# A change to a kernel

A Trainium2 kernel in raw Bass. Each change is traced through the code before it is run; then its result is given, and at the end why.

## The inputs

From the reference program:

~~~python
kernel_name = 'mk_macaron_d1_jaxref_r4_24a286'
~~~

The reference program's inputs, by name, type and shape:

~~~text
L0_attn_x: float32 [2, 2048, 256]
L0_attn_Wq: float32 [256, 256]
L0_attn_bq: float32 [256]
L0_attn_Wk: float32 [256, 256]
L0_attn_bk: float32 [256]
L0_attn_Wv: float32 [256, 256]
L0_attn_bv: float32 [256]
L0_attn_Wo: float32 [256, 256]
L0_attn_bo: float32 [256]
L0_ffn_gate_w: float32 [16, 256]
L0_ffn_Wg: float32 [16, 512, 256]
L0_ffn_Wu: float32 [16, 512, 256]
L0_ffn_Wd: float32 [16, 256, 512]
L0_ffn_Ws_g: float32 [512, 256]
L0_ffn_Ws_u: float32 [512, 256]
L0_ffn_Ws_d: float32 [256, 512]
~~~

## The kernel

This version passes the check below. Parts that the changes do not touch are left out, as marked.

~~~python
from contextlib import ExitStack
import numpy as np
B, S, D = 2, 2048, 256
N = B * S
P = 128
NT = N // P
TPB = S // P
NQ = NT // 4
E, F = 16, 512
CAP = S * 2 // E
H, HD = 16, 16
VW = HD + 1
DC = D // P
FC = F // P
ROW = D + E
WQ = 16
EPS = 1e-5
SAFE_NORMS = 14000.0
XQ_AT = 100 * 1024
EARLY = 2
# ... lines 21 to 26 stand in the diff
TURNED = 16
NBITS = 30
ROWS_RING = 4
def by_quad_of(a):
    return a.rearrange("(q t p) d -> q p t d", t=4, p=P)
def nc_at(nc):
    return nc.sbuf_base + -nc.sbuf_base % 32
class Signal:
    def __init__(self, sem, by):
        self.sem, self.by, self.base, self.total = sem, by, 0, 0
# ... lines 37 to 39 left out
    def done(self, ins):
        self.part(ins, self.by)
# ... lines 42 to 44 left out
    def at(self, n):
        return self.sem, self.base + int(n * self.by)
# ... lines 47 to 49 left out
class Steps:
    def __init__(self, sem, names):
        self.sem, self.names, self.K = sem, names, len(names)
        self.at = {n: k for k, n in enumerate(names)}
        assert len(self.at) == self.K
# ... lines 55 to 63 left out
    def done(self, ins, name):
        assert self.names[self.next] == name, (self.names[self.next], name)
        self.next = (self.next + 1) % self.K
        ins.then_inc(self.sem, 1)
    def skip(self, eng, i, names):
# ... lines 69 to 72 left out
        for n in names:
            assert self.names[self.next] == n, (self.names[self.next], n)
# ... lines 75 to 87 left out
        self.mode, self.S, self.V, self.P, self.free = None, 0, 0, 0, 0
        self.exps, self.scored, self.valued, self.masked = [], [], [], []
        self.ended, self.begin = {}, None
        self.before, self.step = None, None
# ... lines 92 to 96 left out
        o.mode, o.S, o.V, o.P, o.free = self.mode, self.S, self.V, self.P, self.free
        o.exps, o.scored, o.valued, o.masked = list(self.exps), list(self.scored), list(self.valued), list(self.masked)
        o.ended = dict(self.ended)
        o.before, o.step = self, step
        return o
class Planner:
    EXP, EXP_ENDS, SCORED, VALUED, FREED = 0.905, 1.03, 0.21, 0.1, 0.08
    DRAIN, KEYS, SCORES, ROWS, VALUES, PIECE = 0.114, 0.12, 0.213, 0.026, 0.427, 0.78
    COPY, ADD, MASK, MASK_IN, MASK_OUT = 3.0, 1.5, 0.65, 0.1, 0.8
    WAITING, LATE, WIDTH, RUN = 0.6, 2.0, 100, 3
# ... lines 107 to 109 left out
        self.NU, self.NI = len(frees), len(source)
# ... lines 111 to 124 left out
        u, at = o.S, o.pe
# ... lines 126 to 142 left out
        at = max(o.pe, o.exps[self.source[i]] + self.FREED)
# ... lines 144 to 159 left out
    def piece(self, o):
# ... lines 161 to 170 left out
        n.pe, n.mode, n.P, n.free = max(o.pe + self.DRAIN, o.bank[j % 2]) + self.PIECE, "P", k + 1, w
# ... lines 172 to 175 left out
    def plan(self):
# ... lines 177 to 180 left out
        for w in range(self.NU - self.ring):
            reached = {}
            for o in level:
                o = self.scores(o)
                for _ in range(self.RUN + 1):
                    if o is None:
                        break
                    for c in (o, self.piece(o)):
                        if c is not None:
                            late = c.act + self.EXP * (w + 4 - len(c.exps)) + self.WAITING * self.waiting(c)
# ... lines 191 to 214 left out
        while o.before is not None:
            steps.append(o.step)
# ... lines 217 to 223 left out
class Program:
# ... lines 225 to 242 left out
    def region(self, st, name, size):
        at = self.nc.sbuf_base + -self.nc.sbuf_base % 32
        st.sb(name, [P, size // 4])
        assert self.nc.sbuf_base == at + size
        return lambda n_, shape, dt, off=0: self.nc.alloc_sbuf_tensor_at(
            f"{name}_{n_}_{self.nc.next_id()}", shape, dt, offset=at + off)
    def settle(self, eng):
        eng.sem_inc(self.settled, 1)
    def scope(self):
# ... lines 252 to 254 left out
        st.sb = lambda name, shape, dt=self.f32: st.enter_context(nc.sbuf_tensor(tag + name, shape, dt))
        st.ps = lambda name, shape, dt=self.f32: st.enter_context(nc.psum_tensor(tag + name, shape, dt))
        st.sem = lambda name: st.enter_context(nc.semaphore(tag + name))
# ... lines 258 to 269 left out
    def load_constants(self, st):
        nc, ALU = self.nc, self.ALU
        self.ident = st.sb("ident", [P, P])
# ... lines 273 to 285 left out
        self.powers = st.sb("powers", [P, NBITS])
        self.gate = st.sb("gate", [P, DC, 7 * 2 * E], self.f32r)
        self.eps = st.sb("eps", [P, 1])
        self.token_of = st.sb("token_of", [P, TPB, E], self.f16)
        self.lead = st.sb("lead", [P, 2, 4])
# ... lines 291 to 296 stand in the diff
        self.lead_x = [nc.alloc_sbuf_tensor_at(f"lead_x{q}", [P, 4, D], self.f32, offset=self.stage_at + LEAD_AT + 2 * DC * 3 * D * 4 + q * 4 * D * 4)
                       for q in range(2)]
        self.qkv_raw = nc.alloc_sbuf_tensor_at("qkv_raw", [P, DC, 3 * D], self.f32, offset=QKV_AT)
        with self.scope() as t, nc.Block() as blk:
            raw, gate = t.sb("raw", [P, 2 * P]), t.sb("gate_raw", [P, DC, E])
            s_in, s_id, s_gate, s_cast = self.own.sem("in"), self.own.sem("ident_in"), self.own.sem("gate_in"), self.own.sem("cast")
            @blk.sync
            def _(sp):
# ... lines 305 to 307 left out
                sp.dma_start(self.ident[:, :], self.ins["c_ident"]).then_inc(s_id, 16)
# ... lines 309 to 316 left out
            def _(dve):
# ... lines 318 to 330 left out
                for tt in range(TPB):
                    dve.tensor_scalar(self.token_of[:, tt, :], self.place.to_broadcast([P, E]), float(tt * P), None, ALU.add)
                dve.wait_ge(s_cast, 2)
                dve.tensor_tensor(self.gate[:, :, at + E:at + 2 * E], gate[:, :, :], self.gate[:, :, at:at + E].bitcast(self.f32),
                                  ALU.subtract).then_inc(s_cast, 1)
                dve.wait_ge(s_cast, 3)
    def ffn(self, x, out, first=0, ready=0, lead=False):
        nc, ALU, ACT, AX, bass = self.nc, self.ALU, self.ACT, self.AX, self.bass
        f32, f32r, bf16 = self.f32, self.f32r, self.bf16
        J, NI, W = NQ, NQ + E, 4 * P
        KN = 6
        with self.scope() as t, nc.Block() as blk:
            KB = 1024
            region = lambda name, size: self.region(t, name, size)
            base = nc.sbuf_base + -nc.sbuf_base % 32
# ... lines 346 to 357 stand in the diff
            xq_all = hidden_at("xq", [P, J, 4, D], f32)
            gl, hf = t.sb("gl", [P, 2, W]), t.sb("hf", [P, 2, W])
            eo = t.sb("eo", [P, 2, 4, D])
            xr = t.sb("xr", [P, 2, 4, ROW])
            wt = t.sb("wt", [P, 2, 4])
# ... lines 363 to 370 left out
            pGU = t.ps("pGU", [P, 4, W])
            pD = t.ps("pD", [P, 2, 2, D])
            pX, pC = t.ps("pX", [P, W]), t.ps("pC", [P, W])
# ... lines 374 to 376 left out
            lgT = spare[:, 1, NT * E:NT * E + W]
            pL = lambda b: pD[:, b, :, :].rearrange("p r d -> p (r d)")
            by_tile = lambda b: (pX, pC)[b][:, :].rearrange("p (t h e) -> p t e h", h=2, e=E)
            pT = lambda q, c: pGU[:, 2 * (q % 2) + c, :]
# ... lines 381 to 383 left out
            ring = lambda q: (q - ready + AHEAD if ready else q) % KN
            kept = [sum(ring(q) == k for q in range(ready, J)) for k in range(KN)]
            def xq(q):
                return held(q) if ready else (self.first_x if q < first else xq_all)[:, q, :, :]
            def xn(q):
                if q < ready:
                    return self.xn_ahead[:, q, :, :] if q < AHEAD else held(q)
                return xn_all[:, ring(q), :, :]
            def row(q, j, cols):
                if q == APART and q < ready:
# ... lines 394 to 409 left out
            s_LT, s_L, s_turned, s_T, s_G, s_U, s_D, s_tot, s_rpe = (sig("pe_" + n_) for n_ in
                ("LT", "L", "rows", "T", "G", "U", "D", "tot", "route"))
            s_std, s_xn, s_xh, s_ex, s_gelu, s_hh, s_wh = (sig("act_" + n_) for n_ in
                ("std", "xn", "xh", "ex", "gelu", "hh", "wh"))
            s_st6, s_mv, s_rstd, s_shift, s_xl, s_soft, s_rowed, s_mul, s_hl, s_ev, s_wl, s_wt, s_dif, s_cnt, s_v, s_go, s_hot, s_idx = (
# ... lines 415 to 622 left out
            def _(t_):
                def turn_x(q):
                    if q >= ready:
                        t_.wait_ge(*s_xn.at(q - ready + 1))
                    elif q < AHEAD:
                        t_.wait_ge(*self.s_ahead.at(q + 1))
                    else:
                        t_.wait_ge(*self.s_norm.at(q + 1))
                    s_xh.wait(t_, 2 * (q - 1))
                    s_xl.wait(t_, 2 * (q - 1))
# ... lines 633 to 636 left out
                def logits(q):
                    t_.wait_ge(*s_xl.at(2 * (q + 1)))
                    b, r = q // 4, q % 4
                    for c in range(DC):
                        for h in range(2):
                            m = t_.matmul(pL(b), self.gate[:, c, (3 - r) * 2 * E:(3 - r) * 2 * E + P], XT[h][:, q, c, :],
                                          start=(r, c, h) == (0, 0, 0), stop=(r, c, h) == (3, DC - 1, 1))
                    s_L.done(m)
                def turn_logits(b):
                    t_.wait_ge(*s_lgT.at(b + 1))
                    for j in range(4):
                        m = t_.transpose((pX, pC)[b][:, j * P:(j + 1) * P], lgT[:, j * P:(j + 1) * P], self.ident[:, :])
# ... lines 649 to 657 left out
                def gu(s, f, hook={}):
                    i = s - 1
                    n, k, col = 4 * i + f, slot(i), column(i)
                    if f == 0:
                        s_xl.wait(t_, 2 * max(i + 1, J))
# ... lines 663 to 666 left out
                    for w, (ps, user, by) in enumerate(((pG, s_gelu, s_G), (pU, s_mul, s_U))):
                        user.wait(t_, n - 1)
                        for c in range(DC):
                            cols = slice(f * P, (f + 1) * P)
                            m = self.product3(t_, ps(f % 2), weight(k, w, 0)[:, c, cols], weight(k, w, 1)[:, c, cols],
                                              XT[0][:, col, c, :], XT[1][:, col, c, :], c == 0, c == DC - 1)
# ... lines 673 to 711 left out
                def turn(item, c):
                    if c == 0:
                        s_rows[item % 2].wait(t_, (item - J) // 2 + 1)
                    if item > J:
                        s_xl.wait(t_, 2 * (item - 1) + c + 1)
                    for q in range(4):
# ... lines 718 to 724 stand in the diff
                    if q == J - 1:
                        turn_logits(0)
                for s in range(1, J + 1):
                    gu(s, 0, {(0, 1): "a"} if s > 1 else {(0, 0): "l"})
                    gu(s, 1, {(0, 1): "b"} if s > 1 else {})
                    if s == 1:
                        t_.wait_ge(*s_soft.at(B))
                        for j in range(4):
                            m = t_.transpose(pX[:, j * P:(j + 1) * P], scores[:, j, :, :, :].rearrange("p b t e -> p (b t e)"),
                                             self.ident[:, :])
# ... lines 735 to 766 left out
            def _(a):
                def deviation(q):
                    n = q - ready
                    a.wait_ge(*s_mv.at(n + 1))
                    s_rstd.wait(a, n - 1)
                    s_std.done(a.activation(std[:, n % 2, :], mv[:, n % 2, :, 1], ACT.Sqrt, bias=self.eps[:, :]))
                def normalize(q):
                    n = q - ready
                    a.wait_ge(*s_shift.at(n + 1))
                    if ready:
                        s_LT.wait(a, ring(q) + 1 if ring(q) < AHEAD else 0)
                    elif q >= KN:
                        s_stored[q % KN].wait(a, 1)
                        s_LT.wait(a, q - KN + 1)
                    for j in range(4):
                        m = a.activation(xn(q)[:, j, :], xq(q)[:, j, :], ACT.Identity, bias=shift[:, n % 2, j:j + 1],
                                         scale=rstd[:, n % 2, j:j + 1])
                    s_xn.done(m)
                def columns(q):
                    a.wait_ge(*s_LT.at(q + 1))
                    for c in range(DC):
                        s_xh.done(a.activation(XT[0][:, q, c, :], pT(q, c), ACT.Copy))
                def gathered(item):
                    s_U.wait(a, 4 * (item - 1))
                    for c in range(DC):
                        s_T.wait(a, 2 * (item - J) + c + 1)
                        s_xh.done(a.activation(XT[0][:, column(item), c, :], turned(c), ACT.Copy))
                def logits_out(b):
                    a.wait_ge(*s_L.at((J // B) * (b + 1)))
                    s_lg.wait(a, b)
                    s_lgT.done(a.activation(lgT, pL(b), ACT.Copy))
# ... lines 798 to 801 left out
                def hidden(s, f):
# ... lines 803 to 810 left out
                    s_hh.done(a.activation(hT[0][:, i % 2, f, :], hf[:, f % 2, :], ACT.Copy))
                def split(item, w):
                    s_raw[w].wait(a, item - J + 2)
                    if item == J:
                        a.wait_ge(*s_LT.at(J))
                        for k in range(KN):
                            s_stored[k].wait(a, kept[k])
                    elif w < 2:
                        s_U.wait(a, 4 * (item - 1))
                    else:
# ... lines 821 to 833 stand in the diff
                else:
                    deviation(0)
                    for q in range(J + 1):
                        if q < J:
                            normalize(q)
                        if q + 1 < J:
                            deviation(q + 1)
                        if q >= 1:
                            columns(q - 1)
# ... lines 843 to 850 left out
                a.wait_ge(*s_xn.at(J - ready))
# ... lines 852 to 866 left out
                if lead:
# ... lines 868 to 870 left out
                    s_wh.done(a.activation(self.lead_w[0][:, :, :], self.qkv_raw[:, :, :], ACT.Copy))
# ... lines 872 to 874 left out
            def _(v):
                def statistics(q):
                    n = q - ready
                    if not ready:
                        v.wait_ge(*s_x[q].at(1))
                    s_mv.wait(v, n - 1)
                    for j in range(4):
                        m = v.bn_stats(st6[:, n % 2, j, :], xq(q)[:, j, :])
                    s_st6.done(m)
                    v.wait_ge(*s_st6.at(n + 1))
                    s_std.wait(v, n - 1)
                    s_shift.wait(v, n - 1)
                    self.settle(v)
                    for j in range(4):
                        m = v.bn_aggr(mv[:, n % 2, j, :], st6[:, n % 2, j, :])
                    s_mv.done(m)
                def scale(q):
                    n = q - ready
                    v.wait_ge(*s_std.at(n + 1))
                    s_xn.wait(v, n - 1)
                    s_rstd.done(v.reciprocal(rstd[:, n % 2, :], std[:, n % 2, :]))
                    v.wait_ge(*s_rstd.at(n + 1))
                    s_shift.done(v.scalar_tensor_tensor(shift[:, n % 2, :], mv[:, n % 2, :, 0], -1.0, rstd[:, n % 2, :],
                                                        ALU.mult, ALU.mult))
                def low_columns(q):
                    for c in range(DC):
                        v.wait_ge(*s_xh.at(2 * q + c + 1))
                        s_xl.done(v.tensor_tensor(XT[1][:, q, c, :], pT(q, c), XT[0][:, q, c, :].bitcast(f32), ALU.subtract))
                def softmax_in(b):
                    ts = slice(b * TPB, (b + 1) * TPB)
                    v.wait_ge(*s_lg.at(b + 1))
                    link(v, v.tensor_reduce(lg[:, ts, :], by_tile(b), AX.X, ALU.add))
                    link(v, v.tensor_reduce(mx[:, ts], lg[:, ts, :], AX.X, ALU.max))
                    s_dif.done(v.tensor_tensor(dif[:, ts, :], lg[:, ts, :], mx[:, ts].unsqueeze(2).to_broadcast([P, TPB, E]),
                                               ALU.subtract))
                def softmax_out(b):
# ... lines 911 to 913 left out
                    link(v, v.tensor_reduce(mx[:, ts], ex[:, ts, :], AX.X, ALU.add))
# ... lines 915 to 924 left out
                def side(s, h):
                    n = search.get((s, h))
                    if n is not None:
# ... lines 928 to 931 left out
                        with nc.allow_low_precision(reason="counts up to 512"):
                            s_cnt.done(v.tensor_scalar(ge[:, :], rows[:, :, :].rearrange("p j k -> p (j k)"), cand[:, :].bitcast(f32),
                                                       None, ALU.is_ge, ALU.add, accum_out=cnt[:, :]))
                        if n + 1 < NBITS:
                            link(v, v.tensor_tensor(either[:, :], cand[:, :], self.bits[:, n + 1:n + 2], ALU.bitwise_or))
                    elif hooks.index((s, h)) == NBITS if (s, h) in hooks else False:
# ... lines 938 to 947 left out
                def low(s, f):
                    i = s - 1
                    v.wait_ge(*s_hh.at(4 * i + f + 1))
                    s_hl.done(v.tensor_tensor(hT[1][:, i % 2, f, :], hf[:, f % 2, :], hT[0][:, i % 2, f, :].bitcast(f32), ALU.subtract))
                def gathered(item):
                    for c in range(DC):
                        v.wait_ge(*s_xh.at(2 * item + c + 1))
                        s_xl.done(v.tensor_tensor(XT[1][:, column(item), c, :], turned(c),
                                                  XT[0][:, column(item), c, :].bitcast(f32), ALU.subtract))
                def evacuate(s, h):
# ... lines 958 to 967 left out
                    for r in range(2):
                        q = 2 * h + r
                        if d < J:
                            m = v.scalar_tensor_tensor(eo[:, k, q, :], pD[:, h, r, :], 0.5, eo[:, k, q, :], ALU.mult, ALU.add)
# ... lines 972 to 983 left out
                    s_ev.wait(v, 2 * (item - 1))
                    col = xr[:, item % 2, :, :].rearrange("p q w -> p w q")[:, D + item - J:D + item - J + 1, :]
                    s_wt.done(v.tensor_copy(wt[:, item % 2, :].unsqueeze(1), col))
                def split(item, w):
# ... lines 988 to 998 stand in the diff
                        self.s_out[k].wait(v, 2)
                    v.wait_ge(*self.s_table.at(READY + 1))
                else:
                    for q in range(J + 3):
                        if q < J:
                            statistics(q)
                        if q >= 3:
                            low_columns(q - 3)
                        if q < J:
                            scale(q)
# ... lines 1009 to 1100 left out
            def _(g):
# ... lines 1102 to 1147 left out
                for q in range(ready, J):
                    g.wait_ge(*s_xn.at(q - ready + 1))
# ... lines 1150 to 1175 left out
    def projections(self, st, x):
        nc, ALU, ACT, bass, AX = self.nc, self.ALU, self.ACT, self.bass, self.AX
        f32, f32r, bf16, sig = self.f32, self.f32r, self.bf16, self.counter
        J, W, KS = NQ, 4 * P, ROWS_RING
        with self.scope() as t, nc.Block() as blk:
# ... lines 1181 to 1211 left out
            s_std, s_xn, s_xh, s_sq, s_hi, s_ve = (sig("proj_act_" + n_) for n_ in ("std", "xn", "xh", "sq", "hi", "v"))
            s_set, s_st6, s_mv, s_rstd, s_shift, s_xl, s_turn, s_norm, s_top, s_flag = (
# ... lines 1214 to 1257 left out
            def _(t_):
                def turn(q):
                    t_.wait_ge(*s_xn.at(q + 1))
                    for c in range(DC):
                        s_xl.wait(t_, 2 * (q - 1) + c + 1)
# ... lines 1263 to 1265 left out
                def rows(n):
                    q, k = n // 4, n % 4
                    t_.wait_ge(*s_xl.at(2 * (q + 1)))
# ... lines 1269 to 1274 left out
                def first_rows():
                    cols = slice(0, P)
                    for c in range(DC):
                        t_.wait_ge(*s_xh.at(c + 1))
                        for h in range(2):
                            t_.matmul(pQ[:, 0, :], w[h][:, c, cols], xT[0][:, 0, c, :], start=(c, h) == (0, 0), stop=False)
                    for c in range(DC):
                        t_.wait_ge(*s_xl.at(c + 1))
# ... lines 1283 to 1325 left out
            def _(a):
                def deviation(q):
                    a.wait_ge(*s_mv.at(q))
                    s_rstd.wait(a, q - 2)
                    s_std.done(a.activation(std[:, q % 2, :], mv[:, q % 2, :, 1], ACT.Sqrt, bias=self.eps[:, :]))
                def normalize(q):
                    s_shift.wait(a, q)
                    s_T.wait(a, 2 * (q - 1))
                    for j in range(4):
                        m = a.activation(xn[:, q % 2, j, :], xq(q)[:, j, :], ACT.Identity, bias=shift_of(q)[:, j:j + 1],
                                         scale=rstd_of(q)[:, j:j + 1])
                        if q == 0 and j < 3:
                            s_n0.done(m)
                    s_xn.done(m)
                def columns(q):
                    s_V.wait(a, 2 * (q - 1))
                    for c in range(DC):
                        a.wait_ge(*s_T.at(2 * q + c + 1))
                        s_xh.done(a.activation(xT[0][:, q % 2, c, :], pX[:, c, :], ACT.Copy))
# ... lines 1345 to 1383 left out
            def _(v):
                def statistics(q):
                    if q == 1:
                        v.wait_ge(*s_x1.at(0))
                    else:
                        s_x[q % 3].wait(v, q // 3 + (q % 3 == 2))
                    s_mv.wait(v, q - 2)
                    for j in range(4):
                        m = v.bn_stats(st6[:, q % 2, j, :], xq(q)[:, j, :])
                    s_st6.done(m)
                    v.wait_ge(*s_st6.at(q))
                    s_std.wait(v, q - 2)
                    s_shift.wait(v, q - 2)
                    self.settle(v)
                    for j in range(4):
                        m = v.bn_aggr(mv[:, q % 2, j, :], st6[:, q % 2, j, :])
                    s_mv.done(m)
                def scale(q):
                    v.wait_ge(*s_std.at(q))
                    s_xn.wait(v, q - 1)
                    s_rstd.done(v.reciprocal(rstd[:, q % 2, :], std[:, q % 2, :]))
                    v.wait_ge(*s_rstd.at(q))
                    s_shift.done(v.scalar_tensor_tensor(shift[:, q % 2, :], mv[:, q % 2, :, 0], -1.0, rstd[:, q % 2, :],
                                                        ALU.mult, ALU.mult))
                def low_columns(q):
                    for c in range(DC):
                        v.wait_ge(*s_xh.at(2 * q + c + 1))
                        s_xl.done(v.tensor_tensor(xT[1][:, q % 2, c, :], pX[:, c, :], xT[0][:, q % 2, c, :].bitcast(f32), ALU.subtract))
                def rotate(n):
# ... lines 1413 to 1415 left out
                    if n < 4 * (S // W):
                        v.wait_ge(*(s_trig[1].at(S // W - 1) if q else s_trig[0].at(1)))
# ... lines 1418 to 1491 left out
    def exact_shift(self):
# ... lines 1493 to 1495 left out
        with self.scope() as t, nc.Block() as blk:
# ... lines 1497 to 1499 left out
            ident = t.sb("ident", [P, P], self.bf16)
            mx = t.sb("mx", [P, TPB])
            halves = t.sb("halves", [TPB, 2, P], self.f32r)
            pS = t.ps("pS", [P, S])
# ... lines 1504 to 1509 left out
            s_mask, s_ident, s_again = self.own.sem("mask"), self.own.sem("ident"), self.own.sem("again")
# ... lines 1511 to 1520 left out
            def _(sp):
                def run(sp):
                    for n in range(ROWS_RING):
                        self.s_rows[n].wait(sp, self.stored(2 * NQ, n))
# ... lines 1525 to 1548 left out
            def _(v):
                def run(v):
                    v.tensor_copy(ident[:, :], self.ident[:, :]).then_inc(s_ident, 1)
# ... lines 1552 to 1590 left out
    def load_head(self, sp, g, hh, cols, loaded):
        k, pair, base = g % 2, hh // 2, 64 * (hh % 2)
        if hh == 0:
            for n in range(ROWS_RING):
                self.s_rows[n].wait(sp, self.stored(2 * NQ // B if g < 4 else 2 * NQ, n))
# ... lines 1596 to 1603 left out
        at = 64 * (hh % 2) + 3 * HD
# ... lines 1605 to 1607 left out
    def attention(self, x, out):
        nc, ALU, ACT, bass = self.nc, self.ALU, self.ACT, self.bass
        f32, f32r, sig = self.f32, self.f32r, self.counter
# ... lines 1611 to 1615 left out
        RING = 3
        with self.scope() as t, nc.Block() as blk:
# ... lines 1618 to 1633 left out
            pS = t.ps("pS", [P, RING, 2, 512])
# ... lines 1635 to 1641 left out
            for p in range(2 * len(whole)):
                units.append(("pair", p, None))
# ... lines 1644 to 1646 left out
            NU = len(units)
# ... lines 1648 to 1654 left out
            items, known, masks = [], [], []
            for j, (g, qb) in enumerate(blocks):
# ... lines 1657 to 1659 left out
                for u, m, what, s in mine:
                    items.append((j, what, s))
                    known.append(u + 2 * m)
                    if m:
                        masks.append((u, j, what, s))
            masks.sort(key=lambda a_: (a_[0], a_[3] if a_[2] == "cut" else 0))
            mask_no = {m[1:]: n for n, m in enumerate(masks)}
            item_no = {i_: n for n, i_ in enumerate(items)}
            final = {j: max(n for n, i_ in enumerate(items) if i_[0] == j) for j in range(len(blocks))}
            first = {j: min(n for n, i_ in enumerate(items) if i_[0] == j) for j in range(len(blocks))}
# ... lines 1670 to 1673 left out
            source = [unit_of[2 * s + 1] if what == "whole" else source_of(j, s) for j, what, s in items]
            share = [1.0 if what == "whole" else (4 - s) / 4 for j, what, s in items]
            mask_of = [mask_no.get(i_) for i_ in items]
# ... lines 1677 to 1679 left out
            slot, split_at, piece_at, piece_behind = Planner(RING, source, share, mask_of, [m[0] for m in masks], frees,
                                               {n: j for j, n in first.items()}, {n: j for j, n in final.items()},
                                               pieces, [last_of(m, c) for m, c, r in pieces]).plan()
            NW = slot[-1] + 1
            late = pieces[len(piece_at):]
# ... lines 1685 to 1688 left out
            done_at = {mc[0]: w for w, mc in piece_at.items() if mc[1:] == (1, 1)}
# ... lines 1690 to 1695 left out
            heads_at = {over[g - 2] - RING: g for g in range(2, NG)}
# ... lines 1697 to 1707 left out
            table_at_of = {m: w for w, m in table_at.items()}
            bias_at = {}
            for m in range(2 * QB):
                behind = [w + 2 for w, mc in split_at.items() if mc == (m - 1, 0)]
                bias_at[quiet(max([BIASED, *behind] + ([table_at_of[m - QB] + TURNED] if m >= QB else [])), 2)] = m
            assert all(w < next(s_ for s_, mc in split_at.items() if mc == (m, 0)) for w, m in bias_at.items())
# ... lines 1714 to 1720 stand in the diff
            s_ln, self.s_norm = sig("attn_dve_ln"), sig("attn_dve_norm")
            s_ones = sig("attn_dve_ones")
            table = by_quad_of(self.table[:, 0:D])
            s_S, s_O, s_piece = (sig("attn_pe_" + n_) for n_ in ("S", "O", "piece"))
            s_exp = sig("attn_act_exp")
# ... lines 1726 to 1733 left out
            def _(sp):
# ... lines 1735 to 1748 left out
                for n in range(ROWS_RING):
                    self.s_rows[n].wait(sp, self.stored(2 * NQ, n))
                for m in range(4):
                    residual(m)
                def heads(g):
                    sp.wait_ge(*s_S.at(over[g - 2] + 1))
# ... lines 1755 to 1767 left out
                for w in range(NW):
# ... lines 1769 to 1774 left out
                    if w == ahead_at:
                        sp.wait_ge(*s_S.at(over[NG - 2] + 1))
                        for q in range(AHEAD):
                            self.s_ahead.done(sp.dma_start(self.xn_ahead[:, q, :, :], table[q]))
# ... lines 1779 to 1781 left out
            def _(t_):
# ... lines 1783 to 1787 left out
                def here(j, h):
                    g = blocks[j][0]
                    if (g, h) not in arrived:
                        arrived.add((g, h))
                        self.s_ld[g % 2][h].wait(t_, g // 2 + 1)
                    if (g, blocks[j][1]) == (0, QB // 2) and "rest" not in arrived:
                        arrived.add("rest")
                        t_.wait_ge(*self.s_rest.at(1))
                def scores(u):
                    kind, a_, b_ = units[u]
                    s_exp.wait(t_, u - RING + 1)
                    to = pS[:, u % RING, :, :]
# ... lines 1800 to 1813 left out
                    s_S.done(m)
                def values(n):
                    j, what, s = items[n]
                    g, qb = blocks[j]
                    if what == "whole":
                        kt, off, wd = whole[s][1], 0, 512
                        t_.wait_ge(*s_exp.at(unit_of[2 * s + 1] + 1))
                        from_ = lambda e: pr[:, (4 * s + e) % (4 * NR), :]
                    else:
                        kt, off, wd = 4 * qb + s, P * s, 512 - P * s
                        s_exp.wait(t_, source_of(j, s) + 1)
                        from_ = lambda e: (prs[:, j % 2, e, 0:384], prs[:, j % 2, 4 + e % 2, 256 * (e // 2):256 * (e // 2) + 256],
                                           prs[:, j % 2, e, 384:512])[s - 1]
                    if items[n] in mask_no:
                        t_.wait_ge(*s_mask.at(mask_no[items[n]] + 1))
                    if n == first[j]:
                        assert off == 0
                        s_copy.wait(t_, j - 1)
                        s_free.wait(t_, max([place[p] + 1 for p, i in piece_behind.items() if i % 2 == j % 2 and i < j], default=0))
# ... lines 1833 to 1836 left out
                    s_O.done(m)
                def project(m_, c, r):
# ... lines 1839 to 1841 left out
                    if (m_, c, r) in late:
                        t_.wait_ge(*s_exp.at(NU))
                        to = at_end(m_, c, r)
# ... lines 1845 to 1853 left out
                for u in range(RING):
                    scores(u)
                n = 0
                for w in range(NW):
                    if w + RING < NU:
                        scores(w + RING)
                    while n < len(items) and slot[n] == w:
                        values(n)
                        n += 1
# ... lines 1863 to 1868 stand in the diff
            def _(a):
                for u, (kind, a_, b_) in enumerate(units):
                    a.wait_ge(*s_S.at(u + 1))
                    if kind == "pair":
                        s = a_ // 2
                        if s >= NR:
                            s_O.wait(a, item_no[whole[s - NR][0], "whole", s - NR] + 1)
                        at = 2 * (a_ % (2 * NR))
                        to = pr[:, at:at + 2, :]
                    else:
                        if a_ >= 2:
# ... lines 1880 to 1885 stand in the diff
                    g.wait_ge(*s_exp.at(u + 1))
                    self.settle(g)
                    if what == "whole":
                        blk_ = pr[:, (4 * s) % (4 * NR):(4 * s) % (4 * NR) + 4, 0:P]
                    elif s == 2:
# ... lines 1891 to 1893 left out
                    s_mask.done(g.affine_select(out=blk_, in_=blk_, compare_op=ALU.is_ge, fill=0.0, base=0,
                                                pattern=[[0, GH], [1, P]], channel_multiplier=-1))
            @blk.vector
            def _(v):
                blocks_of = lambda a_: a_.rearrange("p (k d) -> p k d", d=2 * HD)
                flat = lambda a_: a_.rearrange("p k d -> p (k d)")
                def turn(j, part=slice(0, 512)):
                    v.wait_ge(*s_O.at(final[j] + 1))
                    s_y.wait(v, j)
                    s_copy.done(v.transpose(tO[:, part], pO[:, j % 2, part]))
                def heads_of(j, part=slice(0, 16), again=0):
                    g, qb = blocks[j]
                    c = (g % GB) // 2
                    if j == 0:
                        for k in range(ROWS_RING):
                            self.s_rows[k].wait(v, self.stored(2 * NQ, k))
# ... lines 1910 to 1917 left out
                def split(m, c, part=slice(0, 512), again=0):
# ... lines 1919 to 1926 left out
                    s_yT.done(v.tensor_scalar(yT[0][:, part], yq[:, part], bias_v[:, c:c + 1], None, ALU.add))
                    v.wait_ge(*s_yT.at(2 * k + 1 + 2 * again))
                    s_yT.done(v.scalar_tensor_tensor(yT[1][:, part], yq[:, part], bias_v[:, c:c + 1], yT[0][:, part].bitcast(f32),
                                                     ALU.add, ALU.subtract))
                def with_bias(m):
                    s_xin[m % 4].wait(v, m // 4 + 1)
                    v.wait_ge(*s_b.at(2))
                    s_xb.done(v.tensor_tensor(mine_of(m), mine_of(m), bias[:, :].unsqueeze(1).to_broadcast([P, 4, D]), ALU.add))
                def add(m, c, r):
                    v.wait_ge(*s_xb.at(m + 1))
                    if c == 1:
                        v.wait_ge(*s_free.at(place[m, 0, 1] + 1))
                    v.wait_ge(*s_piece.at(place[m, c, r] + 1))
                    two = acc[:, 4 * (m % QB) + 2 * r:4 * (m % QB) + 2 * r + 2, :]
                    from_ = at_end(m, c, r) if (m, c, r) in late else pO[:, piece_behind[m, c, r] % 2, :]
                    s_free.done(v.tensor_tensor(two, from_.rearrange("p (t d) -> p t d", d=D), two, ALU.add))
# ... lines 1943 to 1947 left out
                def statistics(m):
                    v.wait_ge(*s_free.at(place[m, 1, 1] + 1))
                    for j in range(4):
                        i = v.bn_stats(st6[:, j, :], mine_of(m)[:, j, :])
                    link(i)
                    self.settle(v)
                    for j in range(4):
                        i = v.bn_aggr(mv[:, j, :], st6[:, j, :])
                    link(i)
                def inverse_root():
                    link(v.tensor_scalar(var[:, :], mv[:, :, 1], EPS, None, ALU.add))
                    link(v.tensor_scalar(half_var[:, :], var[:, :], -0.5, None, ALU.mult))
                    link(v.tensor_scalar(seed[:, :], var[:, :].bitcast(self.i32), 1, None, ALU.logical_shift_right))
                    link(v.tensor_scalar(root[:, :].bitcast(self.i32), seed[:, :], -1.0, float(0x5f3759df), ALU.mult, ALU.add))
                    for _ in range(4):
                        link(v.tensor_tensor(square[:, :], root[:, :], root[:, :], ALU.mult))
                        link(v.tensor_tensor(square[:, :], square[:, :], half_var[:, :], ALU.mult))
                        link(v.scalar_tensor_tensor(root[:, :], square[:, :], 1.5, root[:, :], ALU.add, ALU.mult))
                    link(v.scalar_tensor_tensor(shift[:, :], mv[:, :, 0], -1.0, root[:, :], ALU.mult, ALU.mult))
                def normalize(m):
                    if m != APART:
                        s_out[m % 4].wait(v, m // 4 + 1)
                    for j in range(4):
                        i = v.tensor_scalar(rows_of(m, j), mine_of(m)[:, j, :], root[:, j:j + 1], shift[:, j:j + 1], ALU.mult, ALU.add)
                    self.s_norm.done(i)
                s_ones.done(v.memset(sk[:, 1, :, :].bitcast(f32), 1.0))
                for n in range(NW):
                    if n in stats_at:
                        statistics(stats_at[n])
                    if n in root_at:
                        inverse_root()
                    if n in norm_at:
                        normalize(norm_at[n])
                    if n == 60:
# ... lines 1982 to 1984 left out
                        s_wh.done(v.tensor_tensor(wo[1][:, :, :], raw[:, :, :], wo[0][:, :, :].bitcast(f32), ALU.subtract))
# ... lines 1986 to 1988 left out
                    if n in piece_at:
                        add(*piece_at[n])
# ... lines 1991 to 1994 left out
                for m, c in quads:
                    if (m, c, 0) in late and (m, c) != quads[-1]:
                        split(m, c)
                j = len(blocks) - 1
                for again in range(2):
                    turn(j, slice(256 * again, 256 * again + 256))
# ... lines 2001 to 2008 stand in the diff
            assert nc_at(self.nc) == self.stage_at
            self.sq_at, self.sk_at = (self.region(st, n_, 32 * 1024) for n_ in ("sq", "sk"))
            self.sq = self.sq_at("rows", [P, 2, 2, S], self.f32r)
            self.sk = self.sk_at("rows", [P, 2, 2, S], self.f32r)
            self.s_clear = sig("pool_clear")
            self.vres = st.sb("vres", [P, NT, H * VW + 16])
            self.rows_at = self.region(st, "rows", 32 * 1024)
            assert nc_at(self.nc) == self.stage_at + XQ_AT + 32 * 1024
# ... lines 2017 to 2023 left out
def build(nc, ins, out):
    prog = Program(nc, ins, out)
    with prog.scope() as st:
# ... lines 2027 to 2030 left out
        prog.ffn(prog.x2, out, ready=READY)
def layout(inputs):
    a = {k: np.asarray(v) for k, v in inputs.items()}
# ... lines 2034 to 2063 left out
def kernel(**inputs):
# ... lines 2065 to 2069 left out
    ins = {n: nc.dram_tensor(n, a.shape, mybir.dt.from_np(a.dtype), kind="ExternalInput").ap()
           for n, a in arrays.items()}
# ... lines 2072 to 2075 left out
~~~

## The check

Each version is built for the chip and then run in the instruction-level simulator with its race detector on. The run must end, and the outputs must be finite and agree with the reference within bounds. A version can fail by a data race, a semaphore race, a deadlock, NaN or inf, wrong values, a read of memory that it has not written, or a refusal by the build. The simulator fills memory that was never written with NaN and refuses most reads of bytes that still belong to an earlier tile.

## Change 1, to the kernel above

~~~diff
--- before.py
+++ after.py
@@ -21,6 +21,8 @@
 WARM = 128
 LEAD_AT = 16 * 1024
 QKV_AT = 216 * 1024
+COLUMNS_AT = (32 * 1024, 64 * 1024)
+TURNED_EARLY = 2
 AHEAD, READY, APART = 4, 7, 6
 LOADS = 30
 BIASED = 62
@@ -291,6 +293,8 @@
         self.settled = st.sem("settled")
         self.stage_at = nc.sbuf_base + -nc.sbuf_base % 32
         self.first_x = nc.alloc_sbuf_tensor_at("first_x", [P, EARLY, 4, D], self.f32, offset=self.stage_at + XQ_AT)
+        self.columns = [nc.alloc_sbuf_tensor_at(f"columns_ahead{h}", [P, NQ, DC, 4 * P], self.f32r, offset=self.stage_at + COLUMNS_AT[h])
+                        for h in range(2)]
         self.xn_ahead = nc.alloc_sbuf_tensor_at("xn_ahead", [P, AHEAD, 4, D], self.f32, offset=self.stage_at)
         self.lead_w = [nc.alloc_sbuf_tensor_at(f"lead_w{h}", [P, DC, 3 * D], self.f32r, offset=self.stage_at + LEAD_AT + h * DC * 3 * D * 4)
                        for h in range(2)]
@@ -346,12 +350,13 @@
             assert base == self.stage_at
             weights_at = [region("weights0", 24 * KB)]
             raw = [t.sb("raw_g", [P, DC, F]), t.sb("raw_u", [P, DC, F])]
+            assert nc.sbuf_base == base + COLUMNS_AT[0] and COLUMNS_AT[1] == COLUMNS_AT[0] + 32 * KB
             columns_at = [region(f"columns{h}", 32 * KB) for h in range(2)]
             raw.append(t.sb("raw_d", [P, FC, D]))
             assert nc.sbuf_base == base + XQ_AT
             hidden_at = region("hidden", 32 * KB)
             weights_at.append(region("weights1", 24 * KB))
-            XT = [columns_at[h]("XT", [P, J, DC, W], f32r) for h in range(2)]
+            XT = [self.columns[h][:, :, :, :] for h in range(2)]
             wts = [weights_at[k]("wts", [P, 6, DC * F], f32r) for k in range(2)]
             xn_all = weights_at[0]("xn", [P, KN, 4, D], f32)
             hT = [hidden_at(f"hT{h}", [P, 2, FC, W], f32r, 16 * KB * h) for h in range(2)]
@@ -718,7 +723,7 @@
                         m = t_.transpose(turned(c)[:, q * P:(q + 1) * P], xr[:, item % 2, q, c * P:(c + 1) * P], self.ident[:, :])
                     s_T.done(m)
                 for q in range(J + 2):
-                    if q < J:
+                    if (TURNED_EARLY if ready else 0) <= q < J:
                         turn_x(q)
                     if q >= 2:
                         logits(q - 2)
@@ -821,13 +826,11 @@
                         s_D.wait(a, 2 * (item - 1))
                     split_hi(a, slot(item), w)
                 if ready:
-                    for q in range(ready, J):
-                        deviation(q)
-                        if q > ready:
-                            normalize(q - 1)
-                        columns(q - ready)
+                    columns(TURNED_EARLY)
+                    deviation(J - 1)
+                    columns(TURNED_EARLY + 1)
                     normalize(J - 1)
-                    for q in range(J - ready, J):
+                    for q in range(TURNED_EARLY + 2, J):
                         columns(q)
                         if q == J - 2:
                             logits_out(0)
@@ -988,11 +991,10 @@
                     s_wh.wait(v, 3 * (item - J + (0 if ready else 1)) + w + 1)
                     split_lo(v, slot(item), w, s_wl)
                 if ready:
-                    for q in range(ready, J):
-                        statistics(q)
-                        scale(q)
-                        low_columns(q - ready)
-                    for q in range(J - ready, J):
+                    statistics(J - 1)
+                    low_columns(TURNED_EARLY)
+                    scale(J - 1)
+                    for q in range(TURNED_EARLY + 1, J):
                         low_columns(q)
                     softmax_in(0)
                     for k in range(4):
@@ -1714,7 +1716,10 @@
             ahead_at = over[NG - 2] - 1
             assert max(table_at) < NW and len(heads_at) == NG - 2
             s_w, s_b = sig("attn_w", 16), sig("attn_bias", 16)
-            at_end = lambda m, c, r: pS[:, late.index((m, c, r)) % RING, late.index((m, c, r)) // RING, :]
+            assert len(late) <= 2
+            at_end = lambda m, c, r: pS[:, RING - 1, late.index((m, c, r)), :]
+            s_LT, s_xh, s_xl = sig("pe_LT"), sig("act_xh"), sig("dve_xl")
+            pT = lambda q, c: pS[:, q, c, :]
             s_xin = [sig(f"attn_x{k}", 16) for k in range(4)]
             self.s_out = s_out = [sig(f"attn_out{k}", 16) for k in range(4)]
             self.s_table, self.s_ahead = sig("attn_table", 16), sig("attn_ahead", 16)
@@ -1863,6 +1868,13 @@
                     if w in piece_at:
                         project(*piece_at[w])
                 assert n == len(items)
+                t_.wait_ge(*s_exp.at(NU))
+                for q in range(TURNED_EARLY):
+                    t_.wait_ge(*self.s_ahead.at(q + 1))
+                    for j in range(4):
+                        for c in range(DC):
+                            m = t_.transpose(pT(q, c)[:, j * P:(j + 1) * P], self.xn_ahead[:, q, j, c * P:(c + 1) * P], self.ident[:, :])
+                    s_LT.done(m)
                 for piece in late:
                     project(*piece)
             @blk.scalar
@@ -1880,6 +1892,11 @@
                             s_O.wait(a, max(item_no[a_ - 2, "cut", c] for c in ((1, 3), (1, 3), (2,))[b_]) + 1)
                         to = prs[:, a_ % 2, 2 * b_:2 * b_ + 2, :]
                     s_exp.done(a.activation(to, pS[:, u % RING, :, :], ACT.Exp, scale=HD ** -0.5))
+                a.wait_ge(*s_S.at(NU))
+                for q in range(TURNED_EARLY):
+                    a.wait_ge(*s_LT.at(q + 1))
+                    for c in range(DC):
+                        s_xh.done(a.activation(self.columns[0][:, q, c, :], pT(q, c), ACT.Copy))
             @blk.gpsimd
             def _(g):
                 for u, j, what, s in masks:
@@ -2001,8 +2018,17 @@
                 for again in range(2):
                     heads_of(j, slice(8 * again, 8 * again + 8), again)
                     split(*quads[-1], slice(256 * again, 256 * again + 256), again)
-                for piece in late:
+                for piece in late[:-1]:
                     add(*piece)
+                v.wait_ge(*s_O.at(len(items)))
+                def low_columns(q):
+                    for c in range(DC):
+                        v.wait_ge(*s_xh.at(2 * q + c + 1))
+                        s_xl.done(v.tensor_tensor(self.columns[1][:, q, c, :], pT(q, c), self.columns[0][:, q, c, :].bitcast(f32), ALU.subtract))
+                low_columns(0)
+                add(*late[-1])
+                for q in range(1, TURNED_EARLY):
+                    low_columns(q)
     def attn(self, x, out):
         sig = self.counter
         with self.scope() as st:
~~~

### Trace

1. The hunks, in order.
- Constants: `COLUMNS_AT = (32K, 64K)`, `TURNED_EARLY = 2`.
- `load_constants`: `self.columns[h]`, [P, 8, 2, 512] f32r at `stage_at + COLUMNS_AT[h]`.
- `ffn` allocation: an assert on `nc.sbuf_base`; `XT` becomes views of `self.columns`.
- `ffn` TensorE: with `ready`, `turn_x` starts at q=2.
- `ffn` ScalarE and VectorE: q=0,1 are dropped and the order around q=7 changes.
- `attention` names: `at_end` goes to `pS[:, 2, ...]`, `pT(q, c) = pS[:, q, c, :]`, counters `pe_LT`, `act_xh`, `dve_xl`, assert `len(late) <= 2`.
- `attention` TensorE: sixteen transposes before the late pieces. ScalarE: four copies after the exps. VectorE: `low_columns` around `add(*late[-1])`.

2. Address sums. NT is 32, so J = NQ = 8, DC = 2, W = 512. One column half is 8·2·512·4 = 32768 bytes. In `ffn`, `weights0` is 24 KiB and `raw_g`, `raw_u` are 2·512·4 = 4 KiB each, giving 32 KiB: the assert holds. Two 32 KiB regions end at 96 KiB, and `raw_d` (4·256·4 = 4 KiB) ends at 100 KiB, which is `XQ_AT`. The new views lie exactly over the reserved `columns0` and `columns1`.

3. What lives there during attention? `sq` is at 0..32 KiB and `sk` at 32..64 KiB. `vres` is 32·(16·17+16)·4 = 36864 bytes, at 64..100 KiB. The high half of the early columns therefore overwrites `sk`, and the low half overwrites `vres`. `xn_ahead` is 4·4·256·4 = 16 KiB at 0..16 KiB and touches neither.

4. Can the ScalarE copy destroy `sk` before the scores have read it? `a.wait_ge(*s_S.at(NU))` waits for every score unit, and `s_S.done(m)` sits on each unit's last matmul. The copy also follows `s_LT`, issued after `s_exp.at(NU)`. TensorE reads of `sk` are over, and the head loads that fed them landed before.

5. Can VectorE destroy `vres` early? `v.wait_ge(*s_O.at(len(items)))` precedes the first `low_columns`. `s_O.done(m)` comes once per item, so all value matmuls have completed. The late projections use `yT` and `wo`, whose addresses are not printed; nothing visible places them in `vres`.

6. PSUM banks. `pS` is [P, 3, 2, 512] fp32, six banks. Transposes for q=0 use banks 0 and 1 of it, q=1 uses 2 and 3, late pieces use 4 and 5. `t_.wait_ge(*s_exp.at(NU))` ends all reads of the six by the exps. ScalarE starts on q only after `s_LT.at(q+1)`, on the last of that q's eight transposes; TensorE is then on other banks. VectorE takes (q, c) after copy 2q+c+1, while ScalarE is at (q, c+1) or later. The late projections do not share a bank with these readers.

7. Operands. The transpose is fp32 with fp32 `ident` into fp32 PSUM. The subtract has one PSUM input and one SBUF input, inside the limit of one PSUM tensor input. Each output row is 512 fp32 columns, one bank. The transposed slices j·128 match the old `turn_x` layout.

8. Cycle inside attention? TensorE transposes depend on exps and `s_ahead`, neither of which waits for late VectorE adds. VectorE does the last heads and splits, then `late[:-1]`, `low_columns(0)`, then `late[-1]`. TensorE's late projections need `yT`, which VectorE made before its first late add. `s_xh` needs only `s_LT`. No cycle shows. With two late pieces they take distinct banks.

9. `s_ahead`. Four DMAs are issued in one loop with increments of 16 on a single semaphore, and TensorE now waits for 16, then 32, inside the same block. The Trainium skill's DMA page says that with DMAs in flight sharing a semaphore, a partial count can be filled by a later DMA. At `ahead_at = over[NG-2] - 1` the loads are issued, windows ahead of the end, and the removed `ffn` path used the same `at(q + 1)` values. Whether a left-out line waits for the full 64 is not visible. This is an open risk of a semaphore race, not an established one.

10. Second `ffn`, counters. `turn_x(2)` waits `s_xh` 2 and `s_xl` 2; `columns(2)` waits `s_LT.at(3)`; `low_columns(2)` waits `s_xh.at(5)`; `logits(0)` waits `s_xl.at(2)`. These fit only if attention's 2, 4 and 4 increments count. The names match `sig("pe_" + n_)` with LT and `"act_" + n_` with xh. Does the second `ffn`'s request set a new base? If it does, `turn_x(2)` waits for a copy while `columns(2)` waits for a third transpose: a deadlock. The body of `counter` and the place where `base` moves are left out. The first `ffn`'s eight must be excluded somewhere, but where is unseen.

11. If the counts carry over, the end values are right: `s_LT` 2+6 = 8 for `s_LT.at(J)`, `s_xh` and `s_xl` 4+12 = 16 = 2J. `logits(7)` waits 16. `split` and `gathered` keep their numbers.

12. The moved work for q=7. VectorE: `statistics(7)`, `low_columns(2)`, `scale(7)`. ScalarE: `columns(2)`, `deviation(7)`, `columns(3)`, `normalize(7)`. `low_columns(2)` needs `columns(2)`, which precedes `deviation`; `scale` needs `deviation`; `normalize` needs `scale`. `columns(3)` needs `turn_x(3)`, which needs `s_xl` 4, already present, so it does not wait for `scale`. `turn_x(7)` follows `s_xn.at(1)`. `ring(7)` is 4, so `normalize` needs no `s_LT` count. No cycle.

13. Weighing. Space, banks, operands and the overwritten regions all close. The riskiest new access is the low half over `vres`, closed by `v.wait_ge(*s_O.at(len(items)))`. Two things stay unseen: whether the counters carry over (else deadlock) and how the shared `s_ahead` counts are judged. The unchanged counts in `ffn` and the exactly matching counter names agree with carried counts. The forecast leans to a pass, with deadlock as the main alternative.

Verdict before the run: it passes the check (chance of passing: 61 in 100).

### Result

The version passed the check. It also gave the right result on a Trainium2 chip.

## Why change 1 passed

A near version read memory that it had not written, or went out of bounds:

~~~text
RuntimeError: Attempt to read data for sbuf tensor columns0_XT_15677_15678 (id: 146) accessed memory that's potentially conflicting with
  - columns_ahead0_51 (line 296, 
~~~

From that version to this one (the hunks that bear on the fault; 3 others are left out):

~~~diff
--- before.py
+++ after.py
@@ -351,14 +351,11 @@
             weights_at = [region("weights0", 24 * KB)]
             raw = [t.sb("raw_g", [P, DC, F]), t.sb("raw_u", [P, DC, F])]
-            columns_start, columns_at = [], []
-            for h in range(2):
-                columns_start.append(nc.sbuf_base + -nc.sbuf_base % 32)
-                columns_at.append(region(f"columns{h}", 32 * KB))
+            assert nc.sbuf_base == base + COLUMNS_AT[0] and COLUMNS_AT[1] == COLUMNS_AT[0] + 32 * KB
+            columns_at = [region(f"columns{h}", 32 * KB) for h in range(2)]
             raw.append(t.sb("raw_d", [P, FC, D]))
             assert nc.sbuf_base == base + XQ_AT
             hidden_at = region("hidden", 32 * KB)
             weights_at.append(region("weights1", 24 * KB))
-            XT = [columns_at[h]("XT", [P, J, DC, W], f32r) for h in range(2)]
-            assert [base + COLUMNS_AT[h] for h in range(2)] == [columns_start[h] for h in range(2)]
+            XT = [self.columns[h][:, :, :, :] for h in range(2)]
             wts = [weights_at[k]("wts", [P, 6, DC * F], f32r) for k in range(2)]
             xn_all = weights_at[0]("xn", [P, KN, 4, D], f32)
~~~

The change could most easily have broken at the handover of the early columns. Attention writes q=0 and q=1 through `self.columns[0]` and `self.columns[1]`, and the second `ffn` reads them through `XT`. The line that keeps this right is `XT = [self.columns[h][:, :, :, :] for h in range(2)]`: writer and reader use one tensor.

The near version had `XT = [columns_at[h]("XT", [P, J, DC, W], f32r) for h in range(2)]`. Its asserts proved equal addresses, but that line made a second tensor over them. The message says the read of `columns0_XT_15677_15678` conflicts with `columns_ahead0_51`, which is the attention writer's tensor. The deciding rule comes from the check and the message: for most reads, bytes must be read under the tensor that last wrote them. The reading instruction is not named; likely it is a matmul of `logits(0)` in the second `ffn`, the first read there of an early column.

The regions `columns0` and `columns1` still reserve the space. The assert on `nc.sbuf_base` ties them to `COLUMNS_AT`.

In the kernel before the change, all of `XT` was written and read inside one `ffn` under one name, so the `columns_at` form was safe there. Address and layout were equal in the near version, so it would likely be harmless on a chip (not run).

The trace in hindsight. The forecast was right. Step 2 came nearest to the deciding line: its sums hold (32768 bytes per half, 96 KiB and 100 KiB ends), but it settled only the addresses. It never asked under which tensor name the early columns are written and later read, so step 13's "riskiest new access", the low half over `vres`, is not the one on which the near version failed.



Step 10 rested on the left-out body of `counter`, and step 9 on unseen waits after the four `s_ahead` loads. The pass shows that the counts carry into the second `ffn` and that there is no deadlock. For `s_ahead`, no race was reported and one chip result was right, which does not prove that a partial count is safe on every chip run.

To carry over. When a change moves the producer of some buffer bytes into an earlier block, check that the later reader uses the same tensor object as the writer. An assert that the two addresses are equal does not satisfy this checker.
